# A change to a kernel

A Trainium2 kernel in raw Bass. Each change is traced through the code before it is run; then its result is given, and at the end why.

## The inputs

The reference program's inputs, by name, type and shape:

~~~text
x: float32 [4, 128, 128]
ctx_1024: float32 [4, 2048, 128]
mask_BxS2_if0: int32 [4, 2048]
mask_1x1xSxS2_ik0: int32 [1, 1, 128, 2048]
L0_xattn_Wk: float32 [128, 128]
L0_xattn_bk: float32 [128]
L0_xattn_Wv: float32 [128, 128]
L0_xattn_bv: float32 [128]
L0_xattn_Wq: float32 [128, 128]
L0_xattn_bq: float32 [128]
L0_xattn_Woff: float32 [80, 128]
L0_xattn_boff: float32 [80]
L0_xattn_Wo: float32 [128, 128]
L0_xattn_bo: float32 [128]
L0_attn_Wq: float32 [128, 128]
L0_attn_Wk: float32 [128, 128]
L0_attn_Wv: float32 [128, 128]
L0_attn_Wo: float32 [128, 128]
L0_attn_gn_weight: float32 [128]
L0_attn_gn_bias: float32 [128]
L0_ffn_Wg: float32 [8, 128]
L0_ffn_W1: float32 [8, 512, 128]
L0_ffn_b1: float32 [8, 512]
L0_ffn_Wo: float32 [128, 256]
L0_ffn_bo: float32 [128]
L1_xattn_Wq: float32 [128, 128]
L1_xattn_bq: float32 [128]
L1_xattn_Wk: float32 [128, 128]
L1_xattn_bk: float32 [128]
L1_xattn_Wv: float32 [128, 128]
L1_xattn_bv: float32 [128]
L1_xattn_Wo: float32 [128, 128]
L1_xattn_bo: float32 [128]
L1_attn_attention_mask: bool [2, 256]
L1_attn_ln1_w: float32 [128]
L1_attn_ln1_b: float32 [128]
L1_attn_ln2_w: float32 [128]
L1_attn_ln2_b: float32 [128]
L1_attn_conv_w: float32 [128, 2]
L1_attn_Wq: float32 [128, 64]
L1_attn_Wk: float32 [128, 64]
L1_attn_Wv: float32 [128, 128]
L1_attn_Wg: float32 [128, 128]
L1_attn_Wout: float32 [128, 128]
L1_attn_router_w: float32 [16, 8, 2]
L1_attn_w1: float32 [128, 352]
L1_attn_w3: float32 [128, 352]
L1_attn_w2: float32 [352, 128]
L1_ffn_router_w: float32 [8, 128]
L1_ffn_w1: float32 [8, 128, 512]
L1_ffn_w2: float32 [8, 512, 128]
~~~

## The kernel

This version passes the check below. Parts that the changes do not touch are left out, as marked.

~~~python
from contextlib import ExitStack
import concourse.bass as bass
import numpy as np
from concourse import mybir
F32 = mybir.dt.float32
BF16 = mybir.dt.bfloat16
I32 = mybir.dt.int32
ALU = mybir.AluOpType
ACT = mybir.ActivationFunctionType
AX = mybir.AxisListType
P = 128
B = 4
D = 128
S2 = 2048
H = 16
HD = D // H
# ... lines 17 to 28 left out
TOK = B * P
# ... lines 30 to 33 left out
WARM = 13
LN_A, LN_B, LN_C, LN_D, LN_E, LN_E2, LN_F = range(7)
# ... lines 36 to 91 left out
ROWS = {}
_at = 0
for _n, _w in (("bkv", 256), ("bq", D), ("bo", D), ("x_bo", D), ("ff_bo", D), ("x_bv", D), ("rw", 2 * D)):
    ROWS[_n] = slice(_at, _at + _w)
    _at += _w
NROWS = _at
EARLY = ROWS["x_bo"].stop
# ... lines 99 to 147 left out
def program(nc, t, out):
    ctx = ExitStack()
    with ctx:
        def sb(name, shape, dt=F32):
            return ctx.enter_context(nc.sbuf_tensor(name, shape, dt))
        def sem(name):
# ... lines 154 to 159 stand in the diff
        VM = sb("VM", [P, 1])
        MKB = sb("MKB", [P, B, S2 // P], I32)
        pos = sb("pos_sb", [P, S2 // P])
        head16 = sb("head16_sb", [P, H])
        X = sb("X", [P, B, D])
        XH = sb("XH", [P, B, D])
        XT = sb("XT", [P, TOK])
# ... lines 167 to 171 left out
        ident = sb("ident", [P, P])
        rows = sb("rows_sb", [P, NROWS])
        bias_row = sb("bias_row", [1, EARLY])
# ... lines 175 to 184 left out
        w_d = sb("w_d_sb", [P, 4 * D])
# ... lines 186 to 188 left out
        def room(tile, width):
# ... lines 190 to 198 left out
        SCR = sb("SCR", [P, 5120])
# ... lines 200 to 250 left out
        later = room(WTF, 20480)
        PT = later([P, 2, H, P])
        keep = room(KEEP, 5120)
        after = room(KEEP, 5120)
        w_c1 = later([P, NE * 2 * HID0])
        after_c = room(w_c1, 4096)
        after_a = room(SCR, 5120)
        GT = later([P, 2, 4, TOK])
        w_f1 = later([P, NE * HID1])
        w_f2 = later([P, NE * 4 * D])
        SK = keep([P, 4, NK, P])
        PRD = sb("PRD", [P, NK, 8, HD])
# ... lines 263 to 270 left out
        CT = sb("CT", [P, B, D])
        CTA = CT[:, :, :].rearrange("p (a f) n -> p a f n", a=2)
        CTT = sb("CTT", [P, TOK])
# ... lines 274 to 277 left out
        decay = sb("decay", [P, H, P])
        MKF = decay[:, :, :].rearrange("p h t -> p (h t)").bitcast(I32)
        T0 = after([P, B, P])
        T1 = after([P, B, P])
        qT = after([P, B, P])
# ... lines 283 to 286 left out
        QB = in_scr([P, 2, H, P])
# ... lines 288 to 311 left out
        MB = sb("MB", [P, P], BF16)
        identh = sb("identh", [P, P], BF16)
# ... lines 314 to 316 left out
        SS = GT.rearrange("p a j n -> p (a j n)").rearrange("p (a h k) -> p a h k", a=2, h=H)
        MX = sb("MX", [P, B, H])
        MN = sb("MN", [P, B, H])
        ones = sb("ones", [P, P])
# ... lines 321 to 330 left out
        Q2 = after_a([P, B, 2, 64])
        VV = after_c([P, B, D])
        GS = after_c([P, B, D])
        LGT = after_a([P, 2, B, H])
        LGE = after_a([P, 2, B, H])
        PDT = after_a([P, 10, 64])
        NS = after_a([P, B, H])
        OH = after_a([P, B, H])
        SMM = after_a([P, 10, H])
        DT = after_a([P, 10, H])
# ... lines 341 to 347 stand in the diff
            "x", "ident", "rows", "crows", "cols", "w_q", "w_a", "win", "tail", "pos", "sel", "w_b", "w_c",
            "w_c1", "w_d", "w_e", "w_f1", "w_f2", "decay", "flags")}
# ... lines 350 to 357 left out
        a_q_ps, a_qT, a_qq, a_off_ps, a_y, a_r = (sem("a_" + n) for n in ("q_ps", "qT", "qq", "off_ps", "y", "r"))
# ... lines 359 to 362 left out
        ctx_ready, ctxT_ps, ctxT_ready, proj_ps = (sem(n) for n in ("ctx_ready", "ctxT_ps", "ctxT_ready", "proj_ps"))
        xb_ready, x_ready = sem("xb_ready"), sem("x_ready")
# ... lines 365 to 372 left out
        d_mb, d_q_ps, d_q, d_blk, d_s_ps, d_mx, d_mn, d_exp = (
            sem("d_" + n) for n in ("mb", "q_ps", "q", "blk", "s_ps", "mx", "mn", "exp"))
        d_pT_ps, d_pT, d_o_ps, d_om = (sem("d_" + n) for n in ("pT_ps", "pT", "o_ps", "om"))
        l_hc, l_th, l_xt, l_mix, l_qkv_ps, l_qkv, l_q, l_rot = (
            sem("l_" + n) for n in ("hc", "th", "xt", "mix", "qkv_ps", "qkv", "q", "rot"))
        l_ld, l_le, l_oc, l_sq, l_vs, l_ff_ps, l_ffs, l_ff, l_xa = (
            sem("l_" + n) for n in ("ld", "le", "oc", "sq", "vs", "ff_ps", "ffs", "ff", "xa"))
        flag_rows, flag_sum, flag_set = (sem("flag_" + n) for n in ("rows", "sum", "set"))
# ... lines 381 to 387 left out
        gd_q, gd_s_ps, gd_chain, gd_neg, gd_exp, gd_tr, gd_p, gd_o_ps, gd_o, gd_oT_ps, gd_oT = (
# ... lines 389 to 393 left out
        def stage_done(eng, n, h):
            eng.wait_ge(x_ready, 2 * n - 1 + h)
# ... lines 396 to 401 left out
        lane_norms = [(LN_E, 0), (LN_E, 1), (LN_E2, 0), (LN_F, 0), (LN_E2, 1), (LN_F, 1)]
        lane_at = {k: i for i, k in enumerate(lane_norms)}
        lane_var = lambda n, h: 2 * LN_E + lane_at[n, h] + 1
        lane_xhat = lambda n, h: 4 * LN_E + 2 * lane_at[n, h] + 2
        lane_xT = lambda n, h: LN_E + lane_at[n, h] + 1
        lane_done = lambda n, h: LN_E + [k for k in lane_norms if k[0] != LN_E].index((n, h)) + 1
# ... lines 408 to 413 stand in the diff
        def transposed_unit():
            v = BK[:, 5:7, :].rearrange("p a n -> p (a n)")[:, 0:NK * P]
            return v.rearrange("p (k n r) -> p k n r", k=NK, n=8)
        def vcopy(act, v):
            act.wait_ge(a_prod, v + 1)
            act.activation(VS[:, v // 4, v % 4].rearrange("p n d k -> p n d k"),
                           transposed_unit()[:, :, :, HD:2 * HD].rearrange("p k n d -> p n d k"), ACT.Copy).then_inc(a_vs, 1)
# ... lines 421 to 423 left out
        def halves_of(bk0, bk1):
            return [BK[:, bk, 256 * h:256 * h + 256].rearrange("p (b n) -> p b n", b=2) for h, bk in enumerate((bk0, bk1))]
# ... lines 426 to 431 left out
        def _(sp):
            def load(dst, src, s):
                sp.dma_start(dst, src).then_inc(loads[s], 16)
# ... lines 435 to 455 left out
            with sp.If(flagged(sp, 1, FAI)):
                with sp.Fori(0, B) as b:
                    with sp.Fori(0, S2 // P) as c:
                        sp.wait_ge(ga_kv_ps, 1 + b * (S2 // P) + c)
                        sp.dma_start(GCH, t["ctxT"][:, bass.ds(b, 1), bass.ds(c * P, P)].rearrange("p b n -> p (b n)"))\
                          .then_inc(ga_in, 16)
                sp.wait_ge(ga_ctx, 1)
            sp.wait_ge(a_ctx, 4)
            load(w_c1, t["w_c1"], "w_c1")
            load(w_f1, t["w_f1"], "w_f1")
            load(w_f2, t["w_f2"], "w_f2")
# ... lines 467 to 473 stand in the diff
                    with sp.Fori(0, S2 // P) as c:
                        sp.wait_ge(gd_kv_ps, 1 + b * (S2 // P) + c)
                        sp.dma_start(GC, t["ctxT"][:, bass.ds(b, 1), bass.ds(c * P, P)].rearrange("p b n -> p (b n)"))\
                          .then_inc(gd_in, 16)
            for h in range(2):
                sp.wait_ge(e_sum, NE * (h + 1))
                sp.dma_start(out[:, lane_pair(h), :], X[:, lane_pair(h), :]).then_inc(stored, 16)
                sp.wait_ge(stored, 16 * (h + 1))
        @block.gpsimd
        def _(pool):
            chain = [0]
            def settle(ins):
                chain[0] += 1
                ins.then_inc(pool_chain, 1)
                pool.wait_ge(pool_chain, chain[0])
            pool.memset(ones[:, :], 1.0).then_inc(consts_ready, 1)
# ... lines 490 to 511 left out
            for s in STAGES:
# ... lines 513 to 532 left out
                if s == "E":
# ... lines 534 to 542 left out
                    def rotate(h):
# ... lines 544 to 552 left out
                    def bypass(h):
                        pool.wait_ge(l_xa, h + 1)
                        pair = lane_pair(h)
                        pool.tensor_tensor(XB[:, pair, :], X[:, pair, :], CT[:, pair, :], ALU.add).then_inc(xb_ready, 1)
                    pool.wait_ge(loads["crows"], 48)
                    lane_power(LN_E, 0)
                    lane_power(LN_E, 1)
                    rotate(0)
                    rotate(1)
                    lane_power(LN_E2, 0)
                    bypass(0)
                    lane_power(LN_F, 0)
                    lane_power(LN_E2, 1)
                    bypass(1)
                    lane_power(LN_F, 1)
        @block.scalar
        def _(act):
            chain = [0]
            def settle(ins):
                chain[0] += 1
                ins.then_inc(act_chain, 1)
                act.wait_ge(act_chain, chain[0])
# ... lines 575 to 582 left out
            def norm_T(n, bk):
                act.wait_ge(ln_xT_ps, xT_count(n))
                act.activation(XT[:, :], bank(bk), ACT.Copy).then_inc(ln_xT, 1)
# ... lines 586 to 590 left out
            def tail():
                act.wait_ge(kd_ps, 1)
                act.activation(kTd[:, :, :], bank(3), ACT.Identity, bias=col("x_bk")).then_inc(kd_ready, 1)
# ... lines 594 to 600 left out
            for s in STAGES:
                if s == "A":
# ... lines 603 to 620 left out
                    def exponentials(w):
                        act.wait_ge(a_z, w + 1)
                        z = SCO[:, w // 2, 2 * (w % 2):2 * (w % 2) + 2].rearrange("p g n k -> p (g n k)")
                        act.activation(z, z, ACT.Exp, scale=float(-0.5 / np.sqrt(HD))).then_inc(a_exp, 1)
# ... lines 625 to 651 left out
                if s == "B":
# ... lines 653 to 662 left out
                    for some in (slice(0, P), slice(P, TOK)):
                        for j in range(4):
                            ins = act.activation(QM[:, j, some], qT.rearrange("p b t -> p (b t)")[:, some], ACT.Copy,
                                                 scale=head[:, j:j + 1])
# ... lines 667 to 671 left out
                    act.activation(RS, BK[:, 0, 0:P], ACT.Sqrt, bias=col("eps")).then_inc(std_ready, 1)
                if s == "C":
                    norm_T(LN_C, 7)
                    act.wait_ge(r_z, 1)
                    act.activation(EX[:, :, :], EX[:, :, :], ACT.Exp).then_inc(r_exp, 1)
                    for e in range(NE):
                        if e == 1:
                            act.wait_ge(c_wide_ps, 1)
                            act.activation(CW_HI, BK[0:96, 5, :], ACT.Copy).then_inc(c_split, 1)
                        for p in (2 * e, 2 * e + 1):
# ... lines 682 to 685 left out
                            act.activation(SG[:, e % 2, p % 2, :], hbank(2 * p + 1), ACT.Sigmoid, bias=cols[:, o:o + 1])\
                               .then_inc(e_act, 1)
                if s == "D":
# ... lines 689 to 720 stand in the diff
                                act.wait_ge(gd_kv_ps, 1 + it + 1)
                                act.activation(GK[:, bass.ds(c * P, P)], BK[:, 0, 0:P], ACT.Identity, bias=col("x_bk"))\
                                   .then_inc(gd_k, 1)
                            with act.Fori(0, H) as h:
                                it = b * H + h
                                act.wait_ge(gd_neg, it + 1)
                                act.activation(GSC, GSC, ACT.Exp, bias=GR[:, 0:1], accum_out=GR[:, 1:2]).then_inc(gd_exp, 1)
                                for j in range(4):
                                    act.wait_ge(gd_tr, 4 * it + j + 1)
                                    act.activation(GP[:, 4 * j:4 * j + 4, :], bank(4 + j), ACT.Copy).then_inc(gd_p, 1)
                if s == "E":
                    def gate_xT(h):
                        act.wait_ge(l_hc, h + 1)
                        act.activation(XT[:, lane_cols(h)], HT[:, lane_cols(h)], ACT.Tanh).then_inc(l_th, 1)
                    def take_qkvg(h):
# ... lines 736 to 738 left out
                        act.activation(LGT[:, :, pair, :].rearrange("p r b h -> p b r h"),
                                       qkvg[:, :, WE_R:WE_G].rearrange("p b (r h) -> p b r h", r=2), ACT.Copy).then_inc(l_qkv, 1)
                        act.activation(QK[:, pair].rearrange("p b a n -> p b (a n)"), qkvg[:, :, 0:128], ACT.Copy).then_inc(l_qkv, 1)
                        act.activation(TQ[:, pair, :], qkvg[:, :, 0:64], ACT.Tanh, scale=0.5).then_inc(l_qkv, 1)
                        act.activation(VV[:, pair, :], qkvg[:, :, 128:256], ACT.Copy).then_inc(l_qkv, 1)
                        act.activation(GS[:, pair, :], qkvg[:, :, WE_G:WE_O], ACT.Copy).then_inc(l_qkv, 1)
                        act.activation(TG[:, pair, :], qkvg[:, :, WE_G:WE_O], ACT.Tanh, scale=0.5).then_inc(l_qkv, 1)
                    def between(h):
                        act.wait_ge(l_ld, h + 1)
                        act.activation(LGE[:, 0, lane_pair(h), :], LGT[:, 0, lane_pair(h), :], ACT.Tanh, scale=0.5).then_inc(l_le, 1)
                    def square(h):
                        act.wait_ge(l_oc, h + 1)
                        act.activation(OQ[:, lane_pair(h), :], OO[:, lane_pair(h), :], ACT.Square).then_inc(l_sq, 1)
# ... lines 752 to 755 left out
                    def context(h):
                        act.wait_ge(ctxT_ps, h + 3)
                        act.activation(CTT[:, lane_cols(h)], lane_bank(h, 3)[:, 0:256], ACT.Copy).then_inc(ctxT_ready, 1)
                    def second_xT(h):
                        act.wait_ge(ln_xT_ps, lane_xT(LN_E2, h))
                        act.activation(XT[:, lane_cols(h)], lane_bank(h, 1)[:, 0:256], ACT.Identity, scale=col("ln2_w"),
                                       bias=col("ln2_b")).then_inc(ln_xT, 1)
# ... lines 763 to 768 left out
                    def last_xT(h):
                        act.wait_ge(ln_xT_ps, lane_xT(LN_F, h))
                        act.activation(XT[:, lane_cols(h)], lane_bank(h, 0)[:, 0:256], ACT.Copy).then_inc(ln_xT, 1)
                    def route(h):
                        act.wait_ge(r_z, 2 + h)
                        act.activation(EX[:, lane_pair(h), :], EX[:, lane_pair(h), :], ACT.Exp).then_inc(r_exp, 1)
                    def gelu(h, e):
                        if e >= 2:
                            act.wait_ge(e_y_ps, NE * h + e - 1)
                        for p in range(2):
# ... lines 779 to 795 stand in the diff
                    gelu(0, 1)
                    square(1)
# ... lines 798 to 812 left out
        def _(dve):
            chain = [0]
            def settle(ins):
                chain[0] += 1
                ins.then_inc(dve_chain, 1)
                dve.wait_ge(dve_chain, chain[0])
# ... lines 819 to 839 left out
            def norm(n, src, dst):
                for b in range(B):
                    if b % 2 == 0:
                        dve.wait_ge(ln_rstd, 2 * n + 1 + b // 2)
                    ins = dve.tensor_scalar(dst[:, b, :], src[:, b, :], MV[:, b, 0:1], RSTD[:, b:b + 1],
                                            ALU.subtract, ALU.mult)
                    ins.then_inc(ln_xhat, 1)
                dve.wait_ge(ln_xhat, xhat_count(n))
            def of_stage(s):
                return (lambda h: stage_done(dve, nx[s], h)) if nx[s] else None
            def mixing_weights():
# ... lines 851 to 859 left out
                dve.tensor_reduce(w_e[:, WE_R:WE_G].rearrange("p (r h) -> p r h", r=2),
                                  T0[:, 0:2, :].rearrange("p r (h d) -> p r h d", h=H), AX.X, ALU.add).then_inc(l_mix, 1)
                dve.wait_ge(l_mix, 1)
            def residual(s, other, at=halves_of(7, 5)):
                for h in range(2):
                    pair = slice(2 * h, 2 * h + 2)
                    dve.wait_ge(proj_ps, 2 * PROJ.index(s) + 1 + h)
                    dve.tensor_tensor(X[:, pair, :], at[h], other[:, pair, :], ALU.add).then_inc(x_ready, 1)
# ... lines 868 to 878 left out
            dve.tensor_tensor(SEL, pick.unsqueeze(2).to_broadcast([P, 20, P]), spot.unsqueeze(1).to_broadcast([P, 20, P]),
                              ALU.mult).then_inc(a_sel, 1)
            def tail():
                dve.wait_ge(loads["flags"], 80)
                dve.tensor_reduce(GNA[:, 0:1], MKF[:, 0:S2 - P], AX.X, ALU.max, apply_absolute_value=True)
# ... lines 884 to 889 stand in the diff
                dve.wait_ge(loads["crows"], 48)
                dve.tensor_tensor(vd[:, :, :], bank(6).rearrange("p (b n) -> p b n", b=B), over(row("x_bv"), B),
# ... lines 892 to 897 stand in the diff
                    dve.wait_ge(loads["pos"], 32)
                    settle(dve.tensor_tensor(ybias[:, :], boff[:, :], refc, ALU.add))
                    def positions(g):
                        dve.wait_ge(a_off_ps, max(g, 2 * (g > 0)) + 1)
                        return dve.scalar_tensor_tensor(
                            out=by_b(Y[:, g, :]), in0=by_b(off_at(g)),
                            scalar=ybias[:, g:g + 1], in1=loc.unsqueeze(1).to_broadcast([P, B, 64]), op0=ALU.add, op1=ALU.add)
# ... lines 905 to 942 left out
                    def score(v):
                        G = v % 4
                        dve.wait_ge(a_prod, v + 1)
                        dve.tensor_reduce(SCO[:, v // 4, G], PRD[:, :, :, :].rearrange("p k n d -> p n k d"),
                                          AX.X, ALU.add).then_inc(a_sco, 1)
# ... lines 948 to 1108 left out
                if s == "B":
# ... lines 1110 to 1121 left out
                    def take(b):
                        dve.wait_ge(b_o_ps, b + 1)
                        dve.tensor_scalar(T1[:, b, :], BK[:, 4 + b, 0:P], col("gn_w"), None, ALU.mult).then_inc(b_oT, 1)
                    for b in range(B):
                        for g in range(4):
# ... lines 1127 to 1129 left out
                            dve.tensor_tensor(PT[:, b % 2, 4 * g:4 * g + 4, :], bank(g).rearrange("p (h t) -> p h t", h=4),
                                              decay[:, 4 * g:4 * g + 4, :], ALU.mult).then_inc(b_pt, 1)
# ... lines 1132 to 1137 left out
                    settle(dve.tensor_tensor(T1[:, :, :], BK[:, 0:4, 0:P], T1[:, :, :], ALU.mult))
                    dve.tensor_scalar(CTT[:, :], T1[:, :, :].rearrange("p b t -> p (b t)"), col("gn_b"), None, ALU.add)\
                       .then_inc(b_on, 1)
                    residual("B", X)
# ... lines 1142 to 1148 stand in the diff
                    dve.tensor_tensor(EX[:, :, :], lg, over(S1[:, :], NE, 2), ALU.subtract).then_inc(r_z, 1)
                    dve.wait_ge(r_exp, 1)
                    settle(dve.tensor_reduce(S1[:, :], EX[:, :, :], AX.X, ALU.add))
# ... lines 1152 to 1170 left out
                    dve.tensor_reduce(S1[:, :], CW3[:, :, 0, 0:NE], AX.X, ALU.add).then_inc(r_cw, 1)
# ... lines 1172 to 1184 left out
                    def share(e, j):
# ... lines 1186 to 1190 left out
                        dve.tensor_tensor(dst, bank(4 + e % 2), GT[:, e % 2, j, :], ALU.mult).then_inc(c_part, 1)
                    for e in range(NE):
                        gated(e, 0)
                        gated(e, 1)
                        if e == 0:
# ... lines 1196 to 1234 stand in the diff
                        dve.sem_inc(gd_o, 1)
                        dve.wait_ge(gd_in, 16)
# ... lines 1237 to 1240 left out
                        with dve.Fori(0, B) as b:
# ... lines 1242 to 1246 left out
                            with dve.Fori(0, H) as h:
                                it = b * H + h
                                dve.wait_ge(gd_s_ps, 1 + it)
                                dve.tensor_scalar(GQ, qT[:, bass.ds(b, 1), :].rearrange("p b n -> p (b n)"),
                                                  head16[:, bass.ds(h, 1)], None, ALU.mult).then_inc(gd_q, 1)
# ... lines 1252 to 1256 left out
                                dve.tensor_reduce(GR[:, 2:3], GSC, AX.X, ALU.max).then_inc(gd_chain, 1)
# ... lines 1258 to 1260 left out
                                dve.reciprocal(GR[:, 3:4], GR[:, 1:2]).then_inc(gd_chain, 1)
                                dve.wait_ge(gd_chain, 3 * it + 3)
# ... lines 1263 to 1271 stand in the diff
                        pair = lane_pair(h)
                        for b in some:
# ... lines 1274 to 1284 left out
                    def lane_norm(n, h, src):
                        dve.wait_ge(ln_rstd, lane_var(n, h))
                        for b in (2 * h, 2 * h + 1):
                            dve.tensor_scalar(XH[:, b, :], src[:, b, :], MV[:, b, 0:1], RSTD[:, b:b + 1],
                                              ALU.subtract, ALU.mult).then_inc(ln_xhat, 1)
                    def first_stats(h):
                        stage_done(dve, nx["E"], h)
                        lane_stats(LN_E, h, X)
                    mix = lambda i: MIX[:, i:i + 1]
                    def convolve(h):
                        dve.wait_ge(ln_xT_ps, lane_xT(LN_E, h))
# ... lines 1296 to 1305 left out
                    def gated_xT(h):
                        dve.wait_ge(l_th, h + 1)
                        half = XT[:, lane_cols(h)]
                        dve.scalar_tensor_tensor(out=half, in0=half, scalar=1.0, in1=HT[:, lane_cols(h)],
                                                 op0=ALU.add, op1=ALU.mult).then_inc(l_xt, 1)
# ... lines 1311 to 1389 left out
                    def contexts(h):
                        hv, m1, m2 = by_head(h)
                        dve.wait_ge(std_ready, 2 + h)
                        settle(dve.reciprocal(m1, m2))
                        dve.tensor_tensor(hv(CT), hv(OO), over(m1, HD, 2), ALU.mult).then_inc(ctx_ready, 1)
# ... lines 1395 to 1398 left out
                    def attended(h):
                        pair = lane_pair(h)
                        dve.wait_ge(proj_ps, OPROJ[h])
                        dve.tensor_tensor(CT[:, pair, :], lane_bank(h, 0)[:, 0:256].rearrange("p (b n) -> p b n", b=2),
                                          XN[:, pair, :], ALU.add).then_inc(l_xa, 1)
                        dve.wait_ge(l_xa, h + 1)
                        lane_stats(LN_E2, h, CT)
                    def gated_ff(h, js=range(3)):
                        for j in js:
                            w = FFT[j][1]
                            ps = lane_bank(h, (2, 3, 0)[j])[0:w]
                            mine = HF[0:w, j, lane_cols(h)]
                            dve.wait_ge(l_ffs, 3 * h + j + 1)
                            settle(dve.scalar_tensor_tensor(out=mine, in0=mine, scalar=1.0, in1=ps[:, 0:256], op0=ALU.add, op1=ALU.mult))
                            dve.tensor_tensor(mine, ps[:, 256:512], mine, ALU.mult).then_inc(l_ff, 1)
                    def finished(h):
# ... lines 1415 to 1421 left out
                    def chances(h):
                        pair = lane_pair(h)
                        dve.wait_ge(r_lg_ps, 2 + h)
                        lg = lane_bank(h, 1)[:, 0:2 * NE].rearrange("p (b e) -> p b e", b=2)
                        settle(dve.tensor_reduce(S1[:, pair], lg, AX.X, ALU.max))
                        dve.tensor_tensor(EX[:, pair, :], lg, over(S1[:, pair], NE, 2), ALU.subtract).then_inc(r_z, 1)
                    def best_two(h):
# ... lines 1429 to 1446 left out
                    def weigh(h, e):
# ... lines 1448 to 1450 left out
                        for i in range(2):
                            b = 2 * h + i
# ... lines 1453 to 1490 stand in the diff
                    contexts(1)
                    weigh(0, 1)
                    weigh(0, 2)
                    attended(1)
                    lane_norm(LN_E2, 1, CT)
                    weigh(0, 3)
                    gated_ff(1)
# ... lines 1498 to 1508 left out
        def _(pe):
            def norm_T(n, bk, src=XH):
                for b in range(B):
                    pe.wait_ge(ln_xhat, xhat_count(n) - 3 + b)
                    ins = pe.transpose(BK[:, bk, b * P:(b + 1) * P], src[:, b, :], ident[:, :])
                ins.then_inc(ln_xT_ps, 1)
            def stay_warm(bk, n=WARM):
                for _ in range(n):
                    pe.matmul(BK[:, bk, 0:P], ident[:, :], ident[:, :], start=True, stop=True)
# ... lines 1518 to 1522 left out
            def add_row(dst, row1, n, stop=False):
                pe.matmul(dst, ones[0:1, :], row1.unsqueeze(1).to_broadcast([1, n, D]), start=True, stop=stop)
            def project_half(w, h, bk):
                for b in (2 * h, 2 * h + 1):
                    ins = pe.matmul(BK[:, bk, b * P:(b + 1) * P], CTT[:, b * P:(b + 1) * P], w, start=False, stop=(b % 2 == 1))
                ins.then_inc(proj_ps, 1)
# ... lines 1529 to 1537 left out
            def tail():
                pe.wait_ge(loads["w_d"], 16)
                pe.wait_ge(loads["tail"], 16)
                pe.matmul(bank(3), w_d[:, 0:D], TAIL.rearrange("p b n -> p (b n)"), start=True, stop=True)\
                  .then_inc(kd_ps, 1)
                for b in range(B):
                    ins = pe.matmul(BK[:, 6, b * P:(b + 1) * P], TAIL[:, b, :], w_d[:, D:2 * D], start=True, stop=True)
                ins.then_inc(kd_ps, 1)
            for s in STAGES:
                if s == "A":
# ... lines 1548 to 1641 left out
                    def turned(h):
                        pe.wait_ge(a_ctx, 2 * h + 2)
                        for i in (2 * h, 2 * h + 1):
                            ins = pe.transpose(half_of(bank(3 + h), i // 2, i % 2), CT[:, i, :], ident[:, :])
                        ins.then_inc(ctxT_ps, 1)
# ... lines 1647 to 1696 left out
                if s == "B":
# ... lines 1698 to 1713 left out
                    def scores(b):
                        pe.wait_ge(b_blk, 2 if b else 1)
                        for g in range(4):
                            if b:
                                pe.wait_ge(b_pt, 4 * (b - 1) + g + 1)
                            o = 32 * g
                            pe.matmul(bank(g), kT[o:o + 32, b, :], QM[o:o + 32, :, b * P:(b + 1) * P],
                                      start=True, stop=True).then_inc(b_s_ps, 1)
                    def values(b):
# ... lines 1723 to 1747 left out
                if s == "C":
# ... lines 1749 to 1803 left out
                    for b in range(B):
                        ins = joined(last, b, False, True)
# ... lines 1806 to 1862 stand in the diff
                        pe.wait_ge(gd_m0, 2)
                        with pe.Fori(0, B) as b:
                            with pe.Fori(0, S2 // P) as c:
# ... lines 1866 to 1869 left out
                                pe.wait_ge(gd_oT, 1 + b)
                                pe.matmul(BK[:, 0, 0:P], w_d[:, 0:D], GC, start=True, stop=True)
                                pe.matmul(BK[:, 1, 0:P], GC, w_d[:, D:2 * D], start=True, stop=True).then_inc(gd_kv_ps, 1)
# ... lines 1873 to 1890 left out
                                                    stop=(c == S2 // P - 1))
                                ins.then_inc(gd_o_ps, 1)
# ... lines 1893 to 1904 stand in the diff
                        for b in range(2):
                            ins = pe.transpose(lane_bank(h, i)[:, b * P:(b + 1) * P], XH[:, 2 * h + b, :], ident[:, :])
                        ins.then_inc(ln_xT_ps, 1)
                    def project_qkvg(h):
                        pe.wait_ge(l_xt, h + 1)
                        for i in range(2):
                            b = 2 * h + i
                            ins = pe.matmul(lane_bank(h, 1 + i)[:, 0:WE_O], XT[:, b * P:(b + 1) * P], w_e[:, 0:WE_O],
                                            start=True, stop=True)
                        ins.then_inc(l_qkv_ps, 1)
# ... lines 1915 to 1919 left out
                    def project_context(h):
# ... lines 1921 to 1925 left out
                        ins.then_inc(proj_ps, 1)
                    def ff_up(h, js=range(3)):
                        pe.wait_ge(ln_xT, lane_done(LN_E2, h))
# ... lines 1929 to 1935 left out
                    def ff_down(h):
# ... lines 1937 to 1942 left out
                        ins.then_inc(proj_ps, 1)
                    def logits(h):
                        pe.wait_ge(ln_xT, lane_done(LN_F, h))
# ... lines 1946 to 1959 left out
                    def down(h, e):
# ... lines 1961 to 1964 left out
                        for i in range(2):
                            b = 2 * h + i
                            for j in range(4):
                                if i == 0 and j % 2 == 0:
                                    pe.wait_ge(e_act, before_f + 2 * NE * h + 2 * e + j // 2 + 1)
                                w = w_f2[:, (4 * e + j) * D:(4 * e + j + 1) * D]
# ... lines 1971 to 1988 stand in the diff
                    logits(0)
# ... lines 1990 to 2031 left out
~~~

## The check

Each version is built for the chip and then run in the instruction-level simulator with its race detector on. The run must end, and the outputs must be finite and agree with the reference within bounds. A version can fail by a data race, a semaphore race, a deadlock, NaN or inf, wrong values, a read of memory that it has not written, or a refusal by the build. The simulator fills memory that was never written with NaN and refuses most reads of bytes that still belong to an earlier tile.

## Change 1, to the kernel above

~~~diff
--- before.py
+++ after.py
@@ -154,6 +154,7 @@
             return ctx.enter_context(nc.semaphore(name))
         FLA = sb("FLA", [P, 1])
         FLD = sb("FLD", [P, 1])
+        NOTF = sb("NOTF", [P, 1])
         GNA = sb("GNA", [P, 2])
         FAI = sb("FAI", [1, 1], I32)
         FDI = sb("FDI", [1, 1], I32)
@@ -341,7 +342,9 @@
         TQ = after_a([P, B, 64])
         OO = after_c([P, B, D])
         OQ = after_c([P, B, D])
-        HF = room(decay[:, :, :].rearrange("p h t -> p (h t)"), 2048)([P, 3, TOK])
+        in_decay = room(decay[:, :, :].rearrange("p h t -> p (h t)"), 2048)
+        HF = in_decay([P, 3, TOK])
+        GALL = in_decay([P, TOK])
         BK = ctx.enter_context(nc.psum_tensor("BK", [P, 8, 512], F32))
         bank = lambda i: BK[:, i, :]
         loads = {n: sem("in_" + n) for n in (
@@ -408,6 +411,7 @@
         lane_bank = lambda h, i: bank(4 * h + i)
         lane_cols = lambda h: slice(256 * h, 256 * h + 256)
         lane_pair = lambda h: slice(2 * h, 2 * h + 2)
+        DPROJ = (7, 8)
         OPROJ, FPROJ = (9, 11), (10, 12)
         def sample_bank(n):
             return 3 + n % 2
@@ -467,7 +471,7 @@
             sp.wait_ge(b_pt, 16)
             load(MKF, t["mask_q"], "flags")
             with sp.If(flagged(sp, 2, FDI)):
-                sp.wait_ge(d_om, B)
+                sp.wait_ge(d_q, 1)
                 sp.dma_start(GMI, t["mask_q"]).then_inc(gd_in, 16)
                 sp.wait_ge(gd_in, 16)
                 with sp.Fori(0, B) as b:
@@ -689,32 +693,24 @@
                     norm_T(LN_D, 7)
                     act.wait_ge(d_q_ps, 1)
                     act.activation(qT[:, :, :], bank(6), ACT.Identity, bias=col("x_bq")).then_inc(d_q, 1)
-                    def exponentials(b):
-                        for g in range(4):
-                            n = 4 * b + g
-                            act.wait_ge(d_mn, n + 1)
-                            if b >= 2:
-                                act.wait_ge(d_pT_ps, 4 * (b - 2) + g + 1)
-                            for j in range(4):
-                                h = 4 * g + j
-                                ins = act.activation(SS[:, b % 2, h, :], bank(g)[:, j * P:(j + 1) * P], ACT.Exp,
-                                                     scale=float(1.0 / np.sqrt(HD)), bias=MN[:, b, h:h + 1])
-                            ins.then_inc(d_exp, 1)
-                    def turned(b):
-                        for g in range(4):
-                            n = 4 * b + g
-                            act.wait_ge(d_pT_ps, n + 1)
-                            if b >= 2 and g == 0:
-                                act.wait_ge(d_o_ps, b - 1)
-                            act.activation(PT[:, b % 2, 4 * g:4 * g + 4, :], bank(4 + g % 2), ACT.Copy).then_inc(d_pT, 1)
-                    exponentials(0)
-                    for b in range(B):
-                        turned(b)
-                        if b + 1 < B:
-                            exponentials(b + 1)
+                    def exponentials(n):
+                        b, g = n // 4, n % 4
+                        act.wait_ge(d_mn, n + 1)
+                        if b >= 2:
+                            act.wait_ge(d_pT_ps, 4 * (b - 2) + g + 1)
+                        for j in range(4):
+                            h = 4 * g + j
+                            ins = act.activation(SS[:, b % 2, h, :], lane_bank(b // 2, g % 2)[:, j * P:(j + 1) * P], ACT.Exp,
+                                                 scale=float(1.0 / np.sqrt(HD)), bias=MN[:, b, h:h + 1])
+                        ins.then_inc(d_exp, 1)
+                    def turned(n):
+                        b, g = n // 4, n % 4
+                        act.wait_ge(d_pT_ps, n + 1)
+                        if b >= 2 and g == 0:
+                            act.wait_ge(d_o_ps, b - 1)
+                        act.activation(PT[:, b % 2, 4 * g:4 * g + 4, :], lane_bank(b // 2, 2), ACT.Copy).then_inc(d_pT, 1)
                     with act.If(flagged(act, 2, FDI)):
                         act.sem_inc(gd_k, 1)
-                        act.wait_ge(d_om, B)
                         with act.Fori(0, B) as b:
                             with act.Fori(0, S2 // P) as c:
                                 it = b * (S2 // P) + c
@@ -779,17 +775,38 @@
                             act.wait_ge(e_h_ps, before_f + 2 * NE * h + 2 * e + p + 1)
                             act.activation(GT[:, e % 2, 2 * p:2 * p + 2, lane_cols(h)],
                                            lane_bank(h, 2 + p).rearrange("p (a n) -> p a n", a=2), ACT.Gelu).then_inc(e_act, 1)
+                    exponentials(0)
+                    for n in range(7):
+                        exponentials(n + 1)
+                        turned(n)
+                    exponentials(8)
+                    turned(7)
+                    exponentials(9)
+                    turned(8)
+                    exponentials(10)
                     gate_xT(0)
-                    gate_xT(1)
+                    turned(9)
+                    exponentials(11)
                     take_qkvg(0)
+                    turned(10)
+                    exponentials(12)
                     between(0)
-                    take_qkvg(1)
+                    turned(11)
+                    exponentials(13)
+                    turned(12)
+                    exponentials(14)
+                    turned(13)
+                    exponentials(15)
+                    turned(14)
                     square(0)
+                    turned(15)
                     deviation(0)
                     context(0)
-                    between(1)
+                    gate_xT(1)
                     second_xT(0)
                     gate_ff(0)
+                    take_qkvg(1)
+                    between(1)
                     last_xT(0)
                     route(0)
                     gelu(0, 0)
@@ -884,6 +901,7 @@
                 settle(dve.tensor_reduce(GNA[:, 1:2], MKF[:, S2 - P:S2], AX.X, ALU.max, apply_absolute_value=True))
                 dve.tensor_scalar(GNA[:, 0:1], GNA[:, 0:1], 0.0, None, ALU.not_equal)
                 settle(dve.tensor_scalar(GNA[:, 1:2], GNA[:, 1:2], 0.0, None, ALU.is_equal))
+                dve.memset(GALL, 0.0)
                 dve.tensor_tensor(FLD[:, 0:1], GNA[:, 0:1], GNA[:, 1:2], ALU.max).then_inc(flag_rows, 1)
             def tail_values():
                 dve.wait_ge(kd_ps, 2)
@@ -892,6 +910,7 @@
                                   ALU.add).then_inc(vd_ready, 1)
             def tail_flag():
                 dve.wait_ge(flag_sum, 2)
+                settle(dve.tensor_scalar(NOTF[:, :], BK[:, 0, 0:1], 0.0, None, ALU.is_equal))
                 dve.tensor_copy(FDI[:, :], BK[0:1, 0, 0:1]).then_inc(flag_set, 1)
             for s in STAGES:
                 if s == "A":
@@ -1142,7 +1161,6 @@
                 if s == "C":
                     stats(LN_C, X, of_stage(s))
                     norm(LN_C, X, XH)
-                    mixing_weights()
                     dve.wait_ge(r_lg_ps, 1)
                     lg = BK[:, 4, 0:B * NE].rearrange("p (b e) -> p b e", b=B)
                     settle(dve.tensor_reduce(S1[:, :], lg, AX.X, ALU.max))
@@ -1196,39 +1214,30 @@
                             in_rows()
                         share(e, 0)
                         share(e, 1)
-                        if e == 2:
-                            tail()
                     dve.wait_ge(xb_ready, 1)
                     residual("C", XH, down_halves)
                 if s == "D":
                     dve.tensor_copy(identh[:, :], ident[:, :])
                     dve.tensor_scalar(MB[:, :], mtail[:, :], 0, MASKED, ALU.is_equal, ALU.mult).then_inc(d_mb, 1)
                     stats(LN_D, X, of_stage(s))
+                    norm(LN_D, X, XH)
+                    tail()
                     tail_flag()
-                    norm(LN_D, X, XH)
-                    def most(b, g):
-                        n = 4 * b + g
+                    mixing_weights()
+                    def most(n):
+                        b, g = n // 4, n % 4
                         dve.wait_ge(d_s_ps, n + 1)
-                        dve.tensor_reduce(MX[:, b, 4 * g:4 * g + 4], bank(g).rearrange("p (h k) -> p h k", h=4), AX.X, ALU.max)\
-                           .then_inc(d_mx, 1)
-                    def minus(n):
-                        b, g = n // 4, n % 4
+                        dve.tensor_reduce(MX[:, b, 4 * g:4 * g + 4], lane_bank(b // 2, g % 2).rearrange("p (h k) -> p h k", h=4),
+                                          AX.X, ALU.max).then_inc(d_mx, 1)
                         dve.wait_ge(d_mx, n + 1)
                         dve.tensor_scalar(MN[:, b, 4 * g:4 * g + 4], MX[:, b, 4 * g:4 * g + 4], float(-1.0 / np.sqrt(HD)), None,
                                           ALU.mult).then_inc(d_mn, 1)
                     def divide(b):
                         dve.wait_ge(d_o_ps, b + 1)
-                        ov = bank(6 + b % 2)
+                        ov = lane_bank(b // 2, 3)
                         settle(dve.reciprocal(T1[:, b, :], ov[:, P:2 * P]))
-                        dve.tensor_tensor(CTT[:, b * P:(b + 1) * P], ov[:, 0:P], T1[:, b, :], ALU.mult).then_inc(d_om, 1)
-                    for b in range(B):
-                        for g in range(4):
-                            most(b, g)
-                            minus(4 * b + g)
-                        if b:
-                            divide(b - 1)
-                    divide(B - 1)
-                    dve.wait_ge(d_om, B)
+                        dve.scalar_tensor_tensor(out=CTT[:, b * P:(b + 1) * P], in0=ov[:, 0:P], scalar=NOTF[:, :], in1=T1[:, b, :],
+                                                 op0=ALU.mult, op1=ALU.mult).then_inc(d_om, 1)
                     with dve.If(flagged(dve, 2, FDI)):
                         dve.sem_inc(gd_v, 1)
                         dve.sem_inc(gd_oT, 1)
@@ -1263,9 +1272,8 @@
                                 dve.tensor_scalar(GO[:, bass.ds(h * HD, HD)], BK[:, 0, bass.ds(h * HD, HD)], GR[:, 3:4],
                                                   None, ALU.mult).then_inc(gd_o, 1)
                             dve.wait_ge(gd_oT_ps, b + 1)
-                            dve.tensor_copy(CTT[:, bass.ds(b * P, P)], BK[:, 1, 0:P]).then_inc(gd_oT, 1)
+                            dve.tensor_copy(GALL[:, bass.ds(b * P, P)], BK[:, 1, 0:P]).then_inc(gd_oT, 1)
                         dve.wait_ge(gd_oT, 1 + B)
-                    residual("D", X, halves_of(0, 1))
                 if s == "E":
                     def lane_stats(n, h, src):
                         some = (2 * h, 2 * h + 1)
@@ -1453,38 +1461,58 @@
                             ins = dve.scalar_tensor_tensor(out=X[:, b, :], in0=lane_bank(h, e % 2)[:, i * P:(i + 1) * P],
                                                            scalar=CW[:, b, e:e + 1], in1=X[:, b, :], op0=ALU.mult, op1=ALU.add)
                         ins.then_inc(e_sum, 1)
+                    def looked_up(h):
+                        pair = lane_pair(h)
+                        dve.wait_ge(proj_ps, DPROJ[h])
+                        dve.tensor_tensor(X[:, pair, :], lane_bank(h, 0)[:, 0:256].rearrange("p (b n) -> p b n", b=2),
+                                          X[:, pair, :], ALU.add).then_inc(x_ready, 1)
+                    for n in range(9):
+                        most(n)
+                    divide(0)
+                    most(9)
+                    divide(1)
+                    looked_up(0)
                     first_stats(0)
-                    first_stats(1)
+                    most(10)
                     lane_norm(LN_E, 0, X)
-                    lane_norm(LN_E, 1, X)
+                    most(11)
                     convolve(0)
                     gated_xT(0)
-                    convolve(1)
-                    gated_xT(1)
+                    most(12)
                     choices(0)
                     gated_q(0)
+                    most(13)
                     gate_out(0)
                     shares(0)
                     weights(0)
+                    most(14)
                     outputs(0)
+                    divide(2)
                     centred(0)
                     bypass(0)
+                    most(15)
                     variances(0)
+                    contexts(0)
+                    divide(3)
+                    looked_up(1)
+                    first_stats(1)
+                    attended(0)
+                    lane_norm(LN_E, 1, X)
+                    lane_norm(LN_E2, 0, CT)
+                    convolve(1)
+                    gated_xT(1)
+                    gated_ff(0)
                     gated_q(1)
-                    contexts(0)
                     choices(1)
-                    attended(0)
+                    finished(0)
                     shares(1)
-                    lane_norm(LN_E2, 0, CT)
+                    lane_norm(LN_F, 0, X)
                     gate_out(1)
                     weights(1)
-                    gated_ff(0)
-                    finished(0)
-                    lane_norm(LN_F, 0, X)
+                    chances(0)
                     outputs(1)
-                    chances(0)
+                    best_two(0)
                     centred(1)
-                    best_two(0)
                     bypass(1)
                     variances(1)
                     weigh(0, 0)
@@ -1806,57 +1834,63 @@
                         if b % 2:
                             ins.then_inc(proj_ps, 1)
                 if s == "D":
+                    stay_warm(1)
+                    norm_T(LN_D, 7)
                     pe.wait_ge(flag_rows, 2)
                     pe.wait_ge(e_g, 2 * NE)
-                    pe.matmul(BK[0:1, 0, 0:1], FLD[:, :], ones[:, 0:1], start=True, stop=True).then_inc(flag_sum, 1)
-                    stay_warm(1)
-                    norm_T(LN_D, 7)
+                    pe.matmul(BK[:, 0, 0:1], ones[:, :], FLD[:, :], start=True, stop=True).then_inc(flag_sum, 1)
                     pe.wait_ge(ln_xT, xT_count(LN_D))
                     pe.matmul(bank(6), w_d[:, 2 * D:3 * D], XT[:, :], start=True, stop=True).then_inc(d_q_ps, 1)
                     pe.wait_ge(d_q, 1)
                     pe.wait_ge(d_mb, 1)
                     pe.wait_ge(flag_set, 2)
-                    def scores(b):
-                        for g in range(4):
-                            if b:
-                                pe.wait_ge(d_exp, 4 * (b - 1) + g + 1)
-                            pe.matmul(bank(g).rearrange("p (h k) -> p h k", h=4), identh[:, :],
-                                      MB[:, :].unsqueeze(1).to_broadcast([P, 4, P]), start=True, stop=False)
-                        pe.wait_ge(d_blk, b + 1)
-                        for g in range(4):
-                            o = 32 * g
-                            pe.matmul(bank(g), qT[o:o + 32, b, :], QB[o:o + 32, 0, 4 * b:4 * b + 4, :].rearrange("p h t -> p (h t)"),
-                                      start=False, stop=True).then_inc(d_s_ps, 1)
-                    def turn(b, pair):
-                        for g in pair:
-                            n = 4 * b + g
-                            pe.wait_ge(d_exp, n + 1)
-                            if n >= 2:
-                                pe.wait_ge(d_pT, n - 1)
-                            for h in range(4):
-                                ins = pe.transpose(BK[:, 4 + n % 2, h * P:(h + 1) * P], SS[:, b % 2, 4 * g + h, :], ident[:, :])
-                            ins.then_inc(d_pT_ps, 1)
+                    def score(n):
+                        b, g = n // 4, n % 4
+                        bk = lane_bank(b // 2, g % 2)
+                        if n % 8 >= 2:
+                            pe.wait_ge(d_exp, n - 1)
+                        pe.matmul(bk.rearrange("p (h k) -> p h k", h=4), identh[:, :],
+                                  MB[:, :].unsqueeze(1).to_broadcast([P, 4, P]), start=True, stop=False)
+                        if g == 0:
+                            pe.wait_ge(d_blk, b + 1)
+                        o = 32 * g
+                        pe.matmul(bk, qT[o:o + 32, b, :], QB[o:o + 32, 0, 4 * b:4 * b + 4, :].rearrange("p h t -> p (h t)"),
+                                  start=False, stop=True).then_inc(d_s_ps, 1)
+                    def turn(n):
+                        b, g = n // 4, n % 4
+                        pe.wait_ge(d_exp, n + 1)
+                        if n % 8:
+                            pe.wait_ge(d_pT, n)
+                        for h in range(4):
+                            ins = pe.transpose(lane_bank(b // 2, 2)[:, h * P:(h + 1) * P], SS[:, b % 2, 4 * g + h, :], ident[:, :])
+                        ins.then_inc(d_pT_ps, 1)
                     def values(b):
                         pe.wait_ge(d_pT, 4 * b + 4)
                         if b == 0:
                             pe.wait_ge(d_blk, B + 2)
-                        if b >= 2:
-                            pe.wait_ge(d_om, b - 1)
+                        if b % 2:
+                            pe.wait_ge(d_om, b)
                         for c in range(2):
                             for j in range(4):
                                 for g in range(4):
                                     o = 32 * g
                                     lhs = ONEH[:, 0, 32 * j:32 * j + 32] if c else VMD[:, 4 * b + g, 32 * j:32 * j + 32]
-                                    ins = pe.matmul(BK[o:o + 32, 6 + b % 2, c * P:(c + 1) * P], lhs, PT[:, b % 2, 4 * g + j, :],
+                                    ins = pe.matmul(lane_bank(b // 2, 3)[o:o + 32, c * P:(c + 1) * P], lhs, PT[:, b % 2, 4 * g + j, :],
                                                     start=(j == 0), stop=(j == 3))
                         ins.then_inc(d_o_ps, 1)
-                    scores(0)
-                    for b in range(B):
-                        turn(b, (0, 1))
-                        if b + 1 < B:
-                            scores(b + 1)
-                        turn(b, (2, 3))
-                        values(b)
+                    def project_keys(h):
+                        wo_d = w_d[:, 3 * D:4 * D]
+                        pe.wait_ge(d_exp, 8 * h + 8)
+                        bk = lane_bank(h, 0)
+                        add_row(bk[:, 0:256].rearrange("p (b n) -> p b n", b=2), bias_row[:, ROWS["x_bo"]], 2)
+                        for i in range(2):
+                            b = 2 * h + i
+                            pe.matmul(bk[:, i * P:(i + 1) * P], GALL[:, b * P:(b + 1) * P], wo_d, start=False, stop=False)
+                        pe.wait_ge(d_om, 2 * h + 2)
+                        for i in range(2):
+                            b = 2 * h + i
+                            ins = pe.matmul(bk[:, i * P:(i + 1) * P], CTT[:, b * P:(b + 1) * P], wo_d, start=False, stop=(i == 1))
+                        ins.then_inc(proj_ps, 1)
                     with pe.If(flagged(pe, 2, FDI)):
                         pe.sem_inc(gd_kv_ps, 1)
                         pe.sem_inc(gd_s_ps, 1)
@@ -1893,12 +1927,6 @@
                             pe.wait_ge(gd_o, 1 + b * H + H)
                             pe.transpose(BK[:, 1, 0:P], GO, ident[:, :]).then_inc(gd_oT_ps, 1)
                         pe.wait_ge(gd_oT, 1 + B)
-                    pe.wait_ge(d_exp, 4 * B)
-                    for h in range(2):
-                        add_row(halves_of(0, 1)[h], bias_row[:, ROWS["x_bo"]], 2)
-                    for h in range(2):
-                        pe.wait_ge(d_om, 2 * h + 2)
-                        project_half(w_d[:, 3 * D:4 * D], h, h)
                 if s == "E":
                     def lane_norm_T(n, h, i):
                         pe.wait_ge(ln_xhat, lane_xhat(n, h))
@@ -1971,18 +1999,47 @@
                                 ins = pe.matmul(lane_bank(h, e % 2)[:, i * P:(i + 1) * P], GT[:, e % 2, j, b * P:(b + 1) * P], w,
                                                 start=(j == 0), stop=(j == 3))
                         ins.then_inc(e_y_ps, 1)
-                    stay_warm(3)
+                    score(0)
+                    score(1)
+                    for n in range(5):
+                        turn(n)
+                        score(n + 2)
+                    values(0)
+                    turn(5)
+                    score(7)
+                    turn(6)
+                    score(8)
+                    turn(7)
+                    score(9)
+                    values(1)
+                    project_keys(0)
+                    turn(8)
+                    score(10)
                     lane_norm_T(LN_E, 0, 0)
-                    lane_norm_T(LN_E, 1, 0)
+                    turn(9)
+                    score(11)
                     pe.wait_ge(loads["w_e"], 64)
                     pe.wait_ge(l_mix, 1)
                     project_qkvg(0)
-                    project_qkvg(1)
+                    turn(10)
+                    score(12)
+                    turn(11)
+                    score(13)
+                    turn(12)
+                    score(14)
+                    values(2)
+                    turn(13)
+                    score(15)
+                    turn(14)
+                    turn(15)
+                    values(3)
                     turn_context(0)
+                    project_keys(1)
                     project_context(0)
-                    stay_warm(3)
+                    lane_norm_T(LN_E, 1, 0)
                     lane_norm_T(LN_E2, 0, 1)
                     ff_up(0)
+                    project_qkvg(1)
                     ff_down(0)
                     stay_warm(3)
                     lane_norm_T(LN_F, 0, 0)
~~~

### Trace

1. The hunks in order.
 - NOTF [P,1] is added.
 - HF (1536 words) and a new GALL (512 words) share `in_decay`.
 - DPROJ = (7, 8).
 - SP's fallback waits `d_q` instead of `d_om`.
 - Act: `exponentials(n)` and `turned(n)` go per group, on lane banks. They are woven with lane 0 of E, and lane 1's `gate_xT`, `take_qkvg` and `between` move late.
 - DVE tail: GALL memset. `tail_flag`: NOTF from BK[:,0,0:1].
 - `mixing_weights` moves from C to D, and `tail` moves from C's expert loop to D.
 - DVE D: `most(n)`, `divide(b)` with NOTF, fallback output to GALL, residual removed.
 - DVE E: `looked_up(h)` is added, and `first_stats(1)` moves behind `contexts(0)`.
 - PE D: flag matmul moved and widened. `score`, `turn`, `values` and `project_keys` are woven into E.
 - The gpsimd block has no hunk.

2. Space in decay. HF takes words 0..1535 and GALL 1536..2047, of 16*128 = 2048. The bump fits exactly. MKF is the same memory. Does the memset destroy mask words still needed? Both MKF reductions precede it on DVE and the second is settled, so the printed readers are finished. The memset is followed on the same engine by the FLD op that increments `flag_rows`; PE waits `flag_rows` 2 before anything that reads GALL. Closed for the printed readers. GMI's placement is left out.

3. Flag matmul. lhsT `ones[:, :]` [128,128] and rhs FLD [128,1] give [128,1], the sum on every partition. NOTF reads it and is settled, then FDI reads row 0. PE waits `flag_set` 2 before `score(0)` rewrites bank 0. The order PE `norm_T(LN_D, 7)`, then wait `flag_rows`, matches DVE's norm, tail, tail_flag. No cycle here.

4. `stay_warm(1)` now precedes `pe.wait_ge(e_g, 2 * NE)`. Could bank 1 still be read by C's gating? The last `share` follows `gated(NE-1, ...)` on DVE, and C's closing `joined(last, ...)` consumes a shared product. Its wait is left out, so this stays a small open risk.

5. Score banks. n = 0, 1 use banks 0, 1. n = 2 rewrites bank 0 after `d_exp` >= 1, when exponential 0 is done, which itself waited for `most(0)`. n = 7 waits `d_exp` 6. n = 8, 9 use banks 4, 5 afresh. n = 15 waits `d_exp` 14. Correct.

6. Turn banks. `turn(n)` waits `d_pT` n unless n is 0 or 8, so bank 2 or 6 has been copied. At n = 8 bank 6 last held the query projection, which Act read before `d_q`. SS: `exponentials(8)` waits `d_pT_ps` 1, so slot 0 group 0 has been transposed. PT: `turned(8)` waits `d_o_ps` 1. `values(1)` waits `d_om` 1 before reusing bank 3, and `values(3)` waits `d_om` 3. Correct.

7. Projection counts. A, B and C give six increments of `proj_ps`. `project_keys(0)` makes 7, `project_keys(1)` 8, `project_context(0)` 9, `ff_down(0)` 10. These agree with DPROJ, OPROJ[0] and FPROJ[0]. `project_keys(0)` waits `d_exp` 8, so bank 0 is free.

8. SCR. Later tiles from Q2 to TQ take 512+128+128+640+64+64+160+160+256 = 2112 words of `room(SCR, 5120)`. QB takes 4096 words of `in_scr`, and it now stays live until `score(15)`, while Act already writes TQ and LGT for lane 0. If `in_scr` is over SCR the two overlap somewhere. Whether the overlap hits a block not yet scored depends on starts in lines left out. Suspicion open, not counted as certain.

9. D-side progress. DVE does most 0..8, then `divide(0)`, which needs `values(0)`. PE reaches `values(0)` after `turn(4)` and `score(6)`; these need exponentials up to 4 and `turned(3)`, supplied by most 0..4. PE then does `turn(5)`, `score(7)`, `turn(6)`, `score(8)`. `most(9)` needs `score(9)`, after `turn(7)`. `divide(1)` needs `values(1)`, and then `looked_up(0)` follows. This part advances.

10. Lane 0 and lane 1 now differ in time. DVE calls `first_stats(0)` early. It calls `first_stats(1)` only after `contexts(0)`, `divide(3)` and `looked_up(1)`. Does any other engine still expect lane 1's first statistics early? The unchanged Pool order is:
 `lane_power(LN_E, 0)`
 `lane_power(LN_E, 1)`
 `rotate(0)`
 `rotate(1)`.
 `lane_power(LN_E, 1)` turns lane 1's variance into RSTD, the value `lane_norm` waits for through `ln_rstd`. Its body is left out, but its input is what `lane_stats(LN_E, 1, X)` produces inside `first_stats(1)`. The Trainium skill (Trainium Architecture) gives each engine its own instruction stream, so Pool blocked at that wait cannot go on to `rotate(0)`.

11. Is `rotate(0)` needed before `first_stats(1)`? The semaphore family `l_qkv, l_q, l_rot` places rotation between the lane's projections and its attention scores. DVE runs `choices(0)`, `gated_q(0)`, `shares(0)`, `weights(0)`, `outputs(0)` and `contexts(0)`, all before `first_stats(1)`. `contexts(0)` forms CT from OO, the finished attention of lane 0, which cannot exist without lane 0's rotated positions. The exact line waiting on `l_rot` is left out, but it must fall no later than `contexts(0)`.

12. The ring also passes through PE. `looked_up(1)` waits `proj_ps` 8, from `project_keys(1)`. PE issues that after `turn_context(0)`, which transposes the CT that `contexts(0)` signals by `ctx_ready`. So:
 - Pool at `lane_power(LN_E, 1)` waits for `first_stats(1)`.
 - `first_stats(1)` waits for `looked_up(1)`, then `project_keys(1)`, then `turn_context(0)`, then `contexts(0)`.
 - `contexts(0)` waits for lane 0 attention, hence for `rotate(0)`.
 - `rotate(0)` stands behind `lane_power(LN_E, 1)` on Pool.
 Before the change both `first_stats` calls preceded all lane attention, so the Pool order was harmless. No data or timing opens this ring.

13. Norm numbering itself: DVE's order E0, E1, E2-0, F0 still matches `lane_norms`, and PE transposes in that order. Those counts hold; only the interleaving with Pool's rotations is broken.

14. Ranking. The Pool, DVE and PE ring is met on every schedule. The SCR overlap of step 8 could surface slightly earlier as a race, but rests on unseen offsets. The `stay_warm` move is minor. The forecast is that the kernel stops in lane 0 of stage E, with Pool waiting for lane 1's variance.

Verdict before the run: it deadlocks (chance of passing: 6 in 100).

### Result

The version failed with a data race.

~~~text
RaceCondition: Single-core race (core 0)
WRITE(SCR) without proper synchronization with prior op READ(SCR) which is PE instruction #762, but this WRITE is only synchronized with PE instructions through #756.
Prior Instruction I-3650 :  PE Matmult wait:S[d_blk]>=4 out=[dt.float32@BK_set+2048:[[4096, 128], [1, 512]]] in=[dt.float32@SCR_set+1536:[[5120, 32], [1, 512]], dt.float32@KEEP_set+1408:[[5120, 32], [1, 128]]] start_tensor_calc=False stop_tensor_calc=True tile_size=(32, 128) tile_position=(0, 0)  update:S[d_s_ps]++1
Current Instruction I-722 : ACT Activation wait:S[l_qkv_ps]>=1 out=[dt.float32@SCR_set+1536:[[5120, 128], [16, 2], [64, 2], [1, 16]]] in=[dt.float32@BK_set+768:[[4096, 128], [512, 2], [1, 32]], 0, 1, 0] func=ActivationFunctionType.Copy  update:S[l_qkv]++1
~~~

## Trying a fix

Step 8 suspected this fault; steps 10 to 12 name the Pool ring behind it. Act's `LGT` write at SCR word 1536 meets sample 3's keys, read by PE #762 (`d_blk` 4). `LGT` to `TQ` need memory outside `QB`; `rotate(1)` likewise blocks `lane_power(LN_E2, 0)`.

~~~diff
--- before.py
+++ after.py
@@ -331,4 +331,5 @@
         QR = after_a([P, B, 2, 64])
         Q2 = after_a([P, B, 2, 64])
+        after_a = room(QM[:, :, :].rearrange("p j n -> p (j n)"), 2048)
         VV = after_c([P, B, D])
         GS = after_c([P, B, D])
@@ -561,8 +562,8 @@
                     pool.wait_ge(loads["crows"], 48)
                     lane_power(LN_E, 0)
+                    rotate(0)
                     lane_power(LN_E, 1)
-                    rotate(0)
+                    lane_power(LN_E2, 0)
                     rotate(1)
-                    lane_power(LN_E2, 0)
                     bypass(0)
                     lane_power(LN_F, 0)
~~~

The eight tiles take 1600 of the 2048 words of `QM`, whose printed uses all lie in stage B. `Q2` ends at word 1535, and `score(11)` precedes `project_qkvg(0)`, so the tiles left in SCR meet only keys already scored. Pool then serves lane 0's rotation before it needs lane 1, and lane 0's second norm before lane 1's rotation. The main risk is that `QM`, whose line is left out, is itself a view of SCR; another hidden wait on Pool is possible. Chance of passing: 50 in 100.

The patched version failed with a data race.

~~~text
RaceCondition: Single-core race (core 0)
WRITE(SCR) without proper synchronization with prior op WRITE(SCR) which is Activation instruction #190, but this WRITE is only synchronized with Activation instructions through #184.
Prior Instruction I-722 : ACT Activation wait:S[l_qkv_ps]>=1 out=[dt.float32@SCR_set:[[5120, 128], [16, 2], [64, 2], [1, 16]]] in=[dt.float32@BK_set+768:[[4096, 128], [512, 2], [1, 32]], 0, 1, 0] func=ActivationFunctionType.Copy  update:S[l_qkv]++1
Current Instruction I-723 : ACT Activation out=[dt.float32@SCR_set:[[5120, 128], [1, 256]]] in=[dt.float32@BK_set+512:[[4096, 128], [512, 2], [1, 128]], 0, 1, 0] func=ActivationFunctionType.Copy  update:S[l_qkv]++1
~~~

### A second try, on top of the first

The first patch fell short: it moved the tiles onto memory in use. The message shows Act #190, the `LGT` copy, now at SCR word 0, so `QM` is itself a view of SCR; the next copy, `QK[:, pair]`, writes words 0 to 255 over it. The rebinding line of that patch set this off. `LGT` to `TQ` still need memory free of stage D's operands, in 2048 words of `decay` minus `GALL`'s 512. `HF` can trade places: its first write follows `ff_up(0)`, which PE issues after `score(15)` and `values(3)`, so `HF` may take SCR words 1536 to 3071. Seven tiles take 128+128+640+64+160+160+256 = 1536 words; `OH`, 64 words, gets its own tensor. The `QM` view is dropped; the Pool order stays.

~~~diff
--- before.py
+++ after.py
@@ -331,19 +331,18 @@
         QR = after_a([P, B, 2, 64])
         Q2 = after_a([P, B, 2, 64])
-        after_a = room(QM[:, :, :].rearrange("p j n -> p (j n)"), 2048)
+        HF = after_a([P, 3, TOK])
+        in_decay = room(decay[:, :, :].rearrange("p h t -> p (h t)"), 2048)
         VV = after_c([P, B, D])
         GS = after_c([P, B, D])
-        LGT = after_a([P, 2, B, H])
-        LGE = after_a([P, 2, B, H])
-        PDT = after_a([P, 10, 64])
-        NS = after_a([P, B, H])
-        OH = after_a([P, B, H])
-        SMM = after_a([P, 10, H])
-        DT = after_a([P, 10, H])
-        TQ = after_a([P, B, 64])
+        LGT = in_decay([P, 2, B, H])
+        LGE = in_decay([P, 2, B, H])
+        PDT = in_decay([P, 10, 64])
+        NS = in_decay([P, B, H])
+        OH = sb("OH_sb", [P, B, H])[:, :, :]
+        SMM = in_decay([P, 10, H])
+        DT = in_decay([P, 10, H])
+        TQ = in_decay([P, B, 64])
         OO = after_c([P, B, D])
         OQ = after_c([P, B, D])
-        in_decay = room(decay[:, :, :].rearrange("p h t -> p (h t)"), 2048)
-        HF = in_decay([P, 3, TOK])
         GALL = in_decay([P, TOK])
         BK = ctx.enter_context(nc.psum_tensor("BK", [P, 8, 512], F32))
~~~

The seven tiles and `GALL` fill `decay` exactly, and `flag_set` orders the mask reductions before lane 0's projections. `HF` enters SCR only after PE has read every key block and value operand of stage D, whichever half of `QB` those use. `OH` adds 256 bytes per partition, a small build risk. Unseen Pool waits in `rotate` or unseen aliases between stages D and E may still show, since no run has yet gone past lane 0's first copies. Chance of passing: 60 in 100.

The patched version passed the check.

The pass confirms that `LGT` to `TQ` no longer meet live data and that `HF` fits in SCR; the patched version was not run on a chip. The patch cures the race without an added wait, at 256 more bytes per partition for `OH`. The first try's move onto `QM` guessed at a left-out line. The Pool order, resting on left-out waits of `rotate`, was not tested alone.

## Why change 1 failed

Where tiles of two stages share words of a buffer, the new stage's first write to those words must be ordered after the old stage's last read of them. In the earlier kernel every D exponential preceded `take_qkvg(0)` on ScalarE, and those waits covered all printed QB reads. After the change the write waits only for `project_qkvg(0)`, and PE issues `score(12)` after that.

A chip would be harmed. `score(14)` waits `d_exp` 13, from `exponentials(12)`, which ScalarE's strict FIFO puts behind the LGT write. So it reads overwritten QB words (not run). The Trainium skill (Trainium Architecture) calls unsynced concurrent access to the same memory a real hazard.

The trace in hindsight. Step 8 named the right pair of tiles, then left it as "Suspicion open, not counted as certain", and step 14 ranked it below the ring. It did not trace the order: on Act `take_qkvg(0)` stands before `exponentials(12)`, while on PE `score(12)` follows `project_qkvg(0)`. Its conditional overlap was right: 2112 printed words and QB's 4096 give 6208 against SCR's 5120, so the tiles must share words if `in_scr` lies in SCR. The exact starts came only from the message, and the race comes before lane 0's attention, where the ring would close.

The ring of steps 10 to 12 is an inference that rests on left-out waits, and no run reached it: `rotate(0)` stood behind `lane_power(LN_E, 1)`. The trace missed a likely second ring: `rotate(1)` stood before `lane_power(LN_E2, 0)` on Pool, while `project_qkvg(1)`, whose output it presumably rotates, follows `ff_up(0)` on PE, which needs that power. The patched version has neither order. Step 14 allowed that the overlap could surface earlier, and erred in forecasting the deadlock all the same. Step 4's `stay_warm(1)` worry was left unpatched, and the patched version raised no complaint about it.

To carry over. When two stages that once ran one after the other are woven together, list the tiles of both that share one buffer, and for each new early write find the waits or drains that put it after the old stage's last read of the same words. Do this before ranking a later deadlock first.
